# A change to a kernel

A Trainium2 kernel in Tile for eight cores. Each change is traced through the code before it is run; then its result is given, and at the end why.

## The inputs

From the reference program:

~~~python
kernel_name = 'mk_prb_d2_jaxref_r4_36f51a'
~~~

The reference program's inputs, by name, type and shape, before any split over the cores:

~~~text
L0_attn_x: bfloat16 [1, 2048, 512]
L0_attn_wq: bfloat16 [512, 512]
L0_attn_wk: bfloat16 [512, 128]
L0_attn_wv: bfloat16 [512, 128]
L0_attn_wo: bfloat16 [512, 512]
L0_ffn_W_up: bfloat16 [2048, 512]
L0_ffn_W_gate: bfloat16 [2048, 512]
L0_ffn_W_down: bfloat16 [512, 2048]
L1_attn_Wq: bfloat16 [512, 512]
L1_attn_bq: bfloat16 [512]
L1_attn_Wk: bfloat16 [512, 512]
L1_attn_bk: bfloat16 [512]
L1_attn_Wv: bfloat16 [512, 512]
L1_attn_bv: bfloat16 [512]
L1_attn_Wg: bfloat16 [512, 512]
L1_attn_bg: bfloat16 [512]
L1_ffn_Wa: bfloat16 [512, 1536]
L1_ffn_Wp: bfloat16 [512, 512]
L1_ffn_w_std: bfloat16 [16]
L1_ffn_w_rec: bfloat16 [16]
~~~

## The kernel

This version passes the check below. Parts that the changes do not touch are left out, as marked.

~~~python
import math
import ml_dtypes
import numpy as np
import concourse.bass as bass
from concourse import mybir
from concourse.kernels.custom_comms.mesh import (
    tile_mesh_allgather_device,
    tile_mesh_alltoall_device,
)
F32 = mybir.dt.float32
BF = mybir.dt.bfloat16
FH = mybir.dt.float16
# ... lines 13 to 16 left out
GROUPS = [list(range(8))]
# ... lines 18 to 37 left out
def bc(ap, axis, n):
    a = ap.unsqueeze(axis)
    shape = list(a.shape)
    shape[axis] = n
    return a.to_broadcast(shape)
def kernel(tc, ins, outs):
    nc = tc.nc
    out = outs[0]
    x = ins["L0_attn_x"]
    V, S, P, T = nc.vector, nc.scalar, nc.gpsimd, nc.tensor
    eye = np.eye(128, dtype=np.float32)
    idx = np.arange(128)
    upper = (idx[:, None] <= idx[None, :]).astype(np.float32)
    freq = 10000.0 ** (-(np.arange(8, dtype=np.float32) * (2.0 / 16)))
    phase = np.arange(2048, dtype=np.float32)[:, None] * freq[None, :]
    low = np.concatenate([np.arange(64), np.arange(64)])
    mS, mT = np.where(upper.T > 0, 0.0, -1e30), np.where(upper > 0, 0.0, -1e30)
    c_bf = nc.inline_tensor(
        np.concatenate([eye[low], eye[low + 64], mS[low], mS[low + 64], mT[low], mT[low + 64], mS, mT,
                        np.ones((128, 128)), (idx[:, None] == 0) * np.ones((128, 128)), upper], 1).astype(ml_dtypes.bfloat16), name="c_bf")
    c_id = nc.inline_tensor(eye.astype(ml_dtypes.bfloat16), name="c_id")
    c_fh = nc.inline_tensor(eye.astype(np.float16), name="c_fh")
    rope_t = np.repeat(np.stack([np.cos(phase), np.sin(phase)], 1).astype(np.float32), 2, axis=2)
    rope_t = rope_t.reshape(16, 128, 32).transpose(1, 0, 2).reshape(128, 512)
    c_f32 = nc.inline_tensor(
        np.ascontiguousarray(np.concatenate([upper, np.ones((128, 128)), eye, rope_t], 1).astype(np.float32)), name="c_f32")
    from contextlib import ExitStack
    with ExitStack() as es:
        pool = lambda name, bufs: es.enter_context(tc.tile_pool(name=name, bufs=bufs))
        cp = pool("const", 1)
# ... lines 68 to 74 stand in the diff
        ppv = es.enter_context(tc.psum_pool(name="ppv", bufs=1))
        def mm():
            return pmm.tile([128, 512], F32, name="mm")
        def mmh(dt):
            return pmm.tile([128, 4, 128], dt, name="mm")
        cid = cp.tile([128, 128], BF, name="cid")
        cfh = cp.tile([128, 128], FH, name="cfh")
        cbf = cp.tile([128, 1408], BF, name="cbf")
# ... lines 83 to 116 stand in the diff
        nc.sync.dma_start(out=cfh[:], in_=c_fh[:, :])
        idb = cid[:]
        h_e0, h_e1, h_s0, h_s1, h_t0, h_t1, maskS, maskST, onesb, e0, m01 = (cbf[:, i * 128:(i + 1) * 128] for i in range(11))
        idh = cfh[:]
        tri, ones32, id32 = (cf[:, i * 128:(i + 1) * 128] for i in range(3))
        ropet = cf[:, 384:896].rearrange("p (t c f) -> p t c f", t=16, c=2)
        wl = [cp.tile([128, 512], BF, name=f"wl{i}") for i in range(2)]
        for i, nm in enumerate("qkvg"):
            nc.sync.dma_start(out=wl[i // 2][64 * (i % 2):64 * (i % 2) + 64, :], in_=ins["L1_attn_W" + nm][:, :])
        brow = cp.tile([128, 256], BF, name="brow")
        wa = ins["L1_ffn_Wa"].rearrange("(k p) n -> p k n", p=128)
        was = cp.tile([128, 4, 192], BF, name="was")
        for o, w, base_ in ((0, 48, 0), (48, 48, 384), (96, 64, 768), (160, 16, 1280), (176, 16, 1408)):
            nc.sync.dma_start(out=was[:, :, o:o + w], in_=wa[:, :, bass.ds(pid * w + base_, w)])
        wsr = cp.tile([128, 2, 2], BF, name="wsr")
        nc.sync.dma_start(out=wsr[:, 0, :], in_=ins["L1_ffn_w_std"][:].partition_broadcast(128))
        nc.sync.dma_start(out=wsr[:, 1, :], in_=ins["L1_ffn_w_rec"][:].partition_broadcast(128))
        wo = cp.tile([128, 4, 512], BF, name="wo")
        nc.sync.dma_start(out=wo[:], in_=ins["L0_attn_wo"].rearrange("(k p) n -> p k n", p=128))
        wp = cp.tile([128, 4, 512], BF, name="wp")
        nc.sync.dma_start(out=wp[:], in_=ins["L1_ffn_Wp"].rearrange("(k p) n -> p k n", p=128))
        qT0 = [None] * 4
        qT1 = [None] * 4
        kT0 = [cp.tile([128, 512], BF, name=f"kT0_{c}") for c in range(4)]
        v0 = [cp.tile([128, 4, 17], FH, name=f"v0_{c}") for c in range(4)]
        kT1 = [cp.tile([128, 2, 512], BF, name=f"kT1_{c}") for c in range(4)]
        v1 = [cp.tile([128, 4, 2, 33], FH, name=f"v1_{c}") for c in range(4)]
        den = cp.tile([128, 4, 2, 4, 2], F32, name="den")
        mode = {"exact": False}
        qa0 = [cp.tile([128, 4, 4, 64], BF, name=f"qa0_{c}") for c in range(2)] * 2
        ka0 = [cp.tile([128, 4, 2, 64], BF, name=f"ka0_{c}") for c in range(2)] * 2
        qa1 = [cp.tile([128, 4, 2, 128], BF, name=f"qa1_{c}") for c in range(2)] * 2
        ka1 = [cp.tile([128, 4, 2, 128], BF, name=f"ka1_{c}") for c in range(2)] * 2
        for c in range(2):
            P.memset(qa0[c][:], 0.0)
            P.memset(ka0[c][:], 0.0)
            P.memset(ka0[c][:, :, :, 48:49], 1.0)
            if c == 0:
                zer = cp.tile([128, 256], FH, name="zer")
                P.memset(zer[:], 0.0)
                for c_ in range(4):
                    P.memset(v0[c_][:, :, 16:17], 1.0)
        def late_memsets():
            P.memset(brow[:], 0.0)
            for i, nm in enumerate("qkvg"):
                nc.sync.dma_start(out=brow[0:1, 64 * i:64 * i + 64], in_=ins["L1_attn_b" + nm][:].unsqueeze(0))
            for c in range(2):
                P.memset(qa1[c][:], 0.0)
                P.memset(ka1[c][:], 0.0)
                P.memset(ka1[c][:, :, :, 96:97], 1.0)
            for c in range(4):
                P.memset(v1[c][:, :, :, 32:33], 1.0)
            for pc in (1, 2):
                z = 4 - slot(pc + 1)
                P.memset(osnd[pc][:, z:z + 4, :], 0.0)
                P.memset(snds[pc][:, z:z + 4, :], 0.0)
        I32 = mybir.dt.int32
        def ln_stats(src, nm, rs):
            n = len(src)
            st = p2.tile([128, 4, 6], F32, name="bnst")
            mv = p2.tile([128, 4, 2], F32, name="bnmv")
            for t in range(n):
                V.bn_stats(out=st[:, t, :], in_=src[t])
                V.bn_aggr(out=mv[:, t, :], in_=st[:, t, :])
            V.tensor_scalar(nm, mv[:, :n, 0], -1.0, None, ALU.mult)
            ve = p2.tile([128, 4], F32, name="ve")
            V.tensor_scalar(ve[:, :n], mv[:, :n, 1], EPS, None, ALU.add)
            yi = p2.tile([128, 4], I32, name="yi")
            yj = p2.tile([128, 4], I32, name="yj")
            V.tensor_single_scalar(yi[:, :n], ve[:, :n].bitcast(I32), 1, ALU.logical_shift_right)
            V.tensor_scalar(yj[:, :n], yi[:, :n], -1.0, float(0x5F3759DF), ALU.mult, ALU.add)
            y = yj[:, :n].bitcast(F32)
            ta = p2.tile([128, 4], F32, name="ta")
            yb = p2.tile([128, 4], F32, name="yb")
            for dst in (yb[:, :n], rs):
                V.tensor_tensor(ta[:, :n], y, y, ALU.mult)
                V.scalar_tensor_tensor(ta[:, :n], ta[:, :n], -0.5, ve[:, :n], ALU.mult, ALU.mult)
                V.scalar_tensor_tensor(dst, ta[:, :n], 1.5, y, ALU.add, ALU.mult)
# ... lines 195 to 198 left out
        def own_stats():
            ln_stats([xo[:, i, :] for i in range(2)], ost[:, 0:2], ost[:, 2:4])
            tile_mesh_allgather_device(tc, allst[:], ost[:], "R p f -> S p R f", replica_groups=GROUPS, stream="s")
# ... lines 202 to 208 left out
        def shift0(ch, sq, rs, qa):
            ns = p2.tile([128, 4, 5], F32, name="ns0")
            V.tensor_reduce(ns[:], sq[:].rearrange("p t (h d) -> p t h d", h=5), AX.X, ALU.add)
            r2 = p2.tile([128, 4], F32, name="r20")
            V.tensor_tensor(r2[:], rs, rs, ALU.mult)
            V.tensor_tensor(ns[:], ns[:], bc(r2[:], 2, 5), ALU.mult)
            km = p2.tile([128, 1], F32, name="km0")
# ... lines 216 to 218 left out
            kx = cp.tile([1, 1], F32, name=f"kx{ch}")
            V.reduce_max(kx[:], ps[0:1, 0:128], axis=AX.X)
            if ch:
                V.tensor_tensor(kx[:], kx[:], kmax[ch - 1][:], ALU.max)
            kmax[ch] = kx
            ps = mm()
            T.matmul(ps[:, 0:1], lhsT=ones32[0:1, :], rhs=kx[:], start=True, stop=True)
            kb = p2.tile([128, 1], F32, name="kb0")
            V.tensor_copy(kb[:], ps[:, 0:1])
            b2 = p2.tile([128, 4, 4], F32, name="b20")
            V.tensor_scalar(b2[:], ns[:, :, 0:4], kb[:, 0:1], None, ALU.mult)
            bi = p2.tile([128, 4, 4], I32, name="bi0")
            V.tensor_single_scalar(bi[:], b2[:].bitcast(I32), 1, ALU.logical_shift_right)
            bj = p2.tile([128, 4, 4], I32, name="bj0")
            V.tensor_scalar(bj[:], bi[:], float(0x1FBB4F2E), None, ALU.add)
            bb = bj[:].bitcast(F32)
            c1 = p2.tile([128, 4, 4], F32, name="c10")
# ... lines 236 to 242 stand in the diff
                if not mode["exact"]:
                    ln_stats([xc[:, t, :] for t in range(4)], nm, rs)
                    col_sums()
            else:
                s0, hi = (4 * ch) % 8, ch // 2
                nm, rs = allst[:, s0:s0 + 4, hi], allst[:, s0:s0 + 4, 2 + hi]
            qT0[ch] = cp.tile([128, 2, 512], BF, name=f"qT_{ch}")
            xT = p2.tile([128, 4, 512], BF, name="xT")
            for t in range(4):
                ps = mmh(BF)
                for k in range(4):
                    T.transpose(ps[:, k, :], xc[:, t, k * 128:(k + 1) * 128], idb)
                (S.copy if first else V.tensor_copy)(xT[:, :, t * 128:(t + 1) * 128], ps[:])
            ps = mm()
            for t in range(4):
                for k in range(4):
                    T.matmul(ps[:, t * 96:(t + 1) * 96], lhsT=xT[:, k, t * 128:(t + 1) * 128], rhs=wqkv[:, k, :], start=k == 0, stop=k == 3)
            qkv = p2.tile([128, 4, 96], F32, name="qkv")
            for t in range(4):
                V.scalar_tensor_tensor(qkv[:, t, :], csum[:], nm[:, t:t + 1], ps[:, t * 96:(t + 1) * 96], ALU.mult, ALU.add)
            qk = qkv[:, :, 0:80]
            sq = p1.tile([128, 4, 80], F32, name="sq0")
            if not mode["exact"]:
                if first:
                    S.activation(sq[:], qk, ACT.Square)
                else:
                    P.tensor_tensor(sq[:], qk, qk, ALU.mult)
            E = V
            rt = p2.tile([128, 4, 2, 16], F32, name="ropers")
            E.tensor_tensor(rt[:].rearrange("p t c f -> p t (c f)"), ropet[:, ch * 4:ch * 4 + 4].rearrange("p t c f -> p t (c f)"), bc(rs, 2, 32), ALU.mult)
            q5 = qk.rearrange("p t (h d) -> p t h d", h=5)
            t1 = p1.tile([128, 4, 80], F32, name="ropec")
            t2 = p1.tile([128, 4, 80], F32, name="ropes")
            V.tensor_tensor(t1[:].rearrange("p t (h d) -> p t h d", h=5), q5, bc(rt[:, :, 0, :], 2, 5), ALU.mult)
            E.tensor_tensor(t2[:].rearrange("p t (h d) -> p t h d", h=5), q5, bc(rt[:, :, 1, :], 2, 5), ALU.mult)
            rot = p2.tile([128, 4, 80], F32, name="rot")
            rv, c_, s_ = (a[:].rearrange("p t (f c) -> p t f c", c=2) for a in (rot, t1, t2))
            V.tensor_tensor(rv[:, :, :, 0], c_[:, :, :, 0], s_[:, :, :, 1], ALU.subtract)
            V.tensor_tensor(rv[:, :, :, 1], c_[:, :, :, 1], s_[:, :, :, 0], ALU.add)
            qa, ka = qa0[ch], ka0[ch]
            q4 = rot[:, :, 0:64].rearrange("p t (h d) -> p t h d", h=4)
            k4 = rot[:, :, 64:80]
            V.tensor_copy(ka[:, :, 0, 0:16], k4)
            V.tensor_tensor(ka[:, :, 0, 32:48], k4, ka[:, :, 0, 0:16], ALU.subtract)
            E.tensor_copy(ka[:, :, 0, 16:32], ka[:, :, 0, 0:16])
            V.tensor_copy(ka[:, :, 1, 0:48], ka[:, :, 0, 0:48])
            V.tensor_copy(qa[:, :, :, 0:16], q4)
            V.tensor_copy(qa[:, :, :, 32:48], qa[:, :, :, 0:16])
            V.tensor_tensor(qa[:, :, :, 16:32], q4, qa[:, :, :, 0:16], ALU.subtract)
            if mode["exact"]:
                V.memset(qa[:, :, :, 48:49], 0.0)
            else:
                shift0(ch, sq, rs, qa)
                if first:
                    V.memset(qa[:, 0, :, 48:49], 0.0)
            E.tensor_tensor(v0[ch][:, :, 0:16], qkv[:, :, 80:96], bc(rs, 2, 16), ALU.mult)
            for pr in range(2):
                ps = mmh(BF)
                for t in range(4):
                    T.transpose(ps[:, t, :], qa[:, t, 2 * pr:2 * pr + 2, :].rearrange("p h c -> p (h c)"), idb)
                (S.copy if first else V.tensor_copy)(qT0[ch][:, pr, :], ps[:].rearrange("p t r -> p (t r)"))
            ps = mmh(BF)
            for t in range(4):
                T.transpose(ps[:, t, :], ka[:, t].rearrange("p h c -> p (h c)"), idb)
            (S.copy if first else V.tensor_copy)(kT0[ch][:], ps[:].rearrange("p t r -> p (t r)"))
        def first_rows():
            qa = qa0[0]
            for r in range(2):
                rr = slice(r * 64, r * 64 + 64)
                ps = mm()
                for pr in range(2):
                    o = ps[:, pr * 128:pr * 128 + 128]
                    T.matmul(o, lhsT=qT0[0][rr, pr, 0:128], rhs=kT0[0][rr, 0:128], start=True, stop=False)
                    T.matmul(o, lhsT=h_e0[rr, :], rhs=h_s0[rr, :], start=False, stop=False)
                    T.matmul(o, lhsT=h_e1[rr, :], rhs=h_s1[rr, :], start=False, stop=True)
                qd = qa[:, 0].rearrange("p (a r) c -> p a r c", r=2)
                V.tensor_reduce(qd[:, :, r, 48:49], ps[:, 0:256].rearrange("p (a k) -> p a k", a=2), AX.X, ALU.max, negate=True)
            ps = mmh(BF)
# ... lines 321 to 326 stand in the diff
            else:
                heads, qT, kT, vv, qa, vw = 1, qT1, kT1, v1, qa1, 33
            rows = 128 // heads
            mcol = 48 if layer == 0 else 96
            nk = 4 * b + 4
            def kT_ap(r, c):
                return kT[c][r * rows:(r + 1) * rows, :] if layer == 0 else kT[c][:, slab, :]
            if not exact:
                qm = qT[b][:, slab, :]
            else:
                for ti in range(4):
                    for r in range(heads):
                        mp = p4.tile([128, 5], F32, name="mp")
                        n = 0
                        for c in range(b + 1):
                            w = 512 if c < b else 128 * (ti + 1)
                            ps = mm()
                            T.matmul(ps[:, :w], lhsT=qT[b][r * rows:(r + 1) * rows, slab, ti * 128:(ti + 1) * 128], rhs=kT_ap(r, c)[:, :w],
                                     start=True, stop=c < b)
                            if c == b and layer == 1:
                                T.matmul(ps[:, w - 128:w], lhsT=idb, rhs=maskS, start=False, stop=True)
                            if c == b and layer == 0:
                                rr = slice(r * 64, r * 64 + 64)
                                T.matmul(ps[:, w - 128:w], lhsT=h_e0[rr, :], rhs=h_s0[rr, :], start=False, stop=False)
                                T.matmul(ps[:, w - 128:w], lhsT=h_e1[rr, :], rhs=h_s1[rr, :], start=False, stop=True)
                            V.reduce_max(mp[:, n:n + 1], ps[:, :w], axis=AX.X)
# ... lines 353 to 358 stand in the diff
                    T.transpose(ps[:, t, :], src, idb)
                qmt = p2.tile([128, 512], BF, name="qm")
                V.tensor_copy(qmt[:], ps[:].rearrange("p t r -> p (t r)"))
                qm = qmt[:]
# ... lines 363 to 369 left out
            if layer == 0:
                order = list(range(nk)) if exact or b else [1, 2, 3, 0]
                for j in order:
                    d = j - 4 * b
                    pe_mask = exact or j == 0
# ... lines 375 to 381 stand in the diff
                            T.matmul(st[:, r, c0:c0 + 128], lhsT=h_e0[rr, :], rhs=h_t0[rr, :], start=False, stop=False)
                            T.matmul(st[:, r, c0:c0 + 128], lhsT=h_e1[rr, :], rhs=h_t1[rr, :], start=False, stop=True)
                    p_ = pt_pool.tile([128, 2, 512], FH if exact else BF, name="pt")
                    S.activation(p_[:, :, c0:], st[:, :, c0:], ACT.Exp, scale=0.25)
                    if d >= 0 and not pe_mask:
# ... lines 387 to 392 stand in the diff
                    p_ = pt_pool.tile([128, 2, 512], FH, name="pt")
                    for jj in range(2):
# ... lines 395 to 401 stand in the diff
                    if j0 < 4 * b:
# ... lines 403 to 408 stand in the diff
                V.tensor_scalar(rec[:], pv[:, :, :, vw - 1:vw], 1e-30, None, ALU.max)
                V.reciprocal(rec[:], rec[:])
            else:
                V.reciprocal(rec[:], pv[:, :, :, vw - 1:vw])
            V.tensor_tensor(dst, pv[:, :, :, 0:vw - 1], rec[:].to_broadcast([128, 4, heads, vw - 1]), ALU.mult)
        ffn = {}
        PIECE = (0, 0, 1, 2)
        F8 = mybir.dt.float8e4
        def slot(ch):
# ... lines 418 to 424 stand in the diff
            V.memset(sums[:], 0.0)
            for i in range(3):
                junk = p2.tile([128, 1024], BF, name="tmp2k")
                S.activation(junk[:], wraw[:, i * 1024:(i + 1) * 1024], ACT.Abs, accum_out=sums[:, i:i + 1])
            tile_mesh_allgather_device(tc, allsums[:], sums[:], "R p f -> S p R f", replica_groups=GROUPS, stream="s")
        def ffn_weights():
            ps = mm()
            T.matmul(ps[:, 0:32], lhsT=ones32, rhs=allsums[:].rearrange("p r f -> p (r f)"), start=True, stop=True)
            sc = cp.tile([128, 4], F32, name="fsc")
            V.tensor_reduce(sc[:], ps[:, 0:32].rearrange("p (r f) -> p f r", r=8), AX.X, ALU.add)
            V.tensor_scalar(sc[:], sc[:], 1.0 / (2048 * 512), 1e-8, ALU.mult, ALU.add)
            th = cp.tile([128, 2, 4], F32, name="fth")
            V.tensor_scalar(th[:, 0, :], sc[:], 0.5, None, ALU.mult)
            V.tensor_scalar(th[:, 1, :], sc[:], -0.5, None, ALU.mult)
            osc = cp.tile([128, 1], F32, name="osc")
            V.tensor_tensor(osc[:], sc[:, 0:1], sc[:, 1:2], ALU.mult)
            V.tensor_tensor(osc[:], osc[:], sc[:, 2:3], ALU.mult)
            V.tensor_scalar(osc[:], osc[:], 0.5, None, ALU.mult)
            ffn["osc"] = osc
            ffn["hup"] = th[:, 0, 0:1]
            for i in range(3):
                neg = p2.tile([128, 1024], BF, name="tmp2k")
                q = cp.tile([128, 1024], BF, name=f"x1_{i}")
                wf = wraw[:, i * 1024:(i + 1) * 1024]
# ... lines 449 to 467 stand in the diff
                V.tensor_scalar(xn[:], xo[:, i, :], ost[:, i:i + 1], ost[:, 2 + i:3 + i], ALU.add, ALU.mult)
                ps = mmh(FH)
                for k in range(4):
# ... lines 471 to 482 stand in the diff
                    V.scalar_tensor_tensor(sl[:], th[:], 1.0, up[:], ALU.add, ALU.mult)
# ... lines 484 to 496 stand in the diff
        def prep1():
            for i in range(2):
                ps = mmh(BF)
                for k in range(4):
# ... lines 501 to 526 stand in the diff
            of = o_rcv[:].rearrange("p r c -> p (r c)")
            for k in range(4):
                T.transpose(ps[:, k, :], of[:, k * 128:(k + 1) * 128], idh)
            oT = p2.tile([128, 4, 128], FH, name="oT")
            V.tensor_copy(oT[:], ps[:])
            acc = mm()
            for k in range(4):
                T.matmul(acc[:], lhsT=oT[:, k, :], rhs=wo[:, k, :], start=k == 0, stop=k == 3)
            x1[pc] = cp.tile([128, 512], F32, name=f"x1_{pc}")
            V.tensor_tensor(x1[pc][:], base[:, 1 if pc else 0, :], acc[:], ALU.add)
            st = p2.tile([128, 2], F32, name="midst")
            ln_stats([x1[pc][:]], st[:, 0:1], st[:, 1:2])
            xn = p2.tile([128, 512], FH, name="xn")
            V.tensor_scalar(xn[:], x1[pc][:], st[:, 0:1], st[:, 1:2], ALU.add, ALU.mult)
            ps = mmh(FH)
            for k in range(4):
# ... lines 543 to 557 stand in the diff
                for k in range(4):
                    T.matmul(ps[:, 0:448], lhsT=every[:, R, k * 128:(k + 1) * 128], rhs=w1[:, k, :], start=k == 0, stop=False)
                T.matmul(ps[:, 0:256], lhsT=e0, rhs=brow[:], start=False, stop=True)
                (V.tensor_copy if ch < 2 else S.copy)(pr[:, t, :], ps[:, 0:448])
# ... lines 562 to 568 stand in the diff
            for t in range(4):
                first = kv_state["n"] == 0
                T.matmul(cum[:, t * 64:(t + 1) * 64], lhsT=tri, rhs=kv[:, t, :], start=True, stop=first)
# ... lines 572 to 594 stand in the diff
                    ps = mmh(BF)
                    for t in range(4):
                        T.transpose(ps[:, t, :], src[:, t, h, :], idb)
                    (V.tensor_copy if ch < 2 else S.copy)(dst[:, h, :], ps[:].rearrange("p t r -> p (t r)"))
        def tail(pc, rcv):
            ps = mmh(FH)
            for k in range(4):
                T.transpose(ps[:, k, :], rcv[:, 1, 2 * k:2 * k + 2, :].rearrange("p r c -> p (r c)"), idh)
            yT = p2.tile([128, 4, 128], FH, name="oT")
            V.tensor_copy(yT[:], ps[:])
            acc = mm()
# ... lines 606 to 616 stand in the diff
        orcv = [None] * 3
        snds = [cp.tile([128, 8, 128], FH, name=f"snd{pc}") for pc in range(3)]
        rcvs = [None] * 3
# ... lines 620 to 637 stand in the diff
            dall = cp.tile([128, 8], F32, name="dall")
            tile_mesh_allgather_device(tc, dall[:], dmin[:], "R p f -> S p (R f)", replica_groups=GROUPS, stream="s")
            V.tensor_reduce(dmin[:], dall[:], AX.X, ALU.min)
            ps = mm()
# ... lines 642 to 646 left out
            V.tensor_copy(fl[:], dfl[:, 1:2])
            return nc.values_load(fl[0:1, 0:1], min_val=0, max_val=1)
        def run(exact):
            mode["exact"] = exact
# ... lines 651 to 695 stand in the diff
            run(True)
~~~

## The check

Each version is built for the chip and then run in the instruction-level simulator with its race detector on. The run must end, and the outputs must be finite and agree with the reference within bounds. A version can fail by a data race, a semaphore race, a deadlock, NaN or inf, wrong values, a read of memory that it has not written, or a refusal by the build. The simulator fills memory that was never written with NaN and refuses most reads of bytes that still belong to an earlier tile. Tile gives a tile its slot at its first write; tiles of one tag take their slots in the order in which the code first writes them, while other ready work may be reordered; a deadlock over slots is found when the kernel is built.

## Change 1, to the kernel above

~~~diff
--- before.py
+++ after.py
@@ -68,7 +68,7 @@
         p1 = pool("work1", 1)
         p2 = pool("work2", 2)
         p4 = pool("work4", 4)
-        p8 = pool("big", 5)
+        p16 = pool("big", 3)
         pt_pool = pool("pt", 7)
         pst = es.enter_context(tc.psum_pool(name="pst", bufs=2))
         pmm = es.enter_context(tc.psum_pool(name="pmm", bufs=3))
@@ -83,34 +83,34 @@
         cf = cp.tile([128, 896], F32, name="cf")
         wqkv = cp.tile([128, 4, 96], BF, name="wqkv")
         xs = {}
-        def load_x(c2, halves):
-            t = p8.tile([128, 8, 512], BF, name="big8")
-            xr = x[0, c2 * 1024:(c2 + 1) * 1024, :].rearrange("(t p) d -> p t d", p=128)
-            for h in range(halves):
-                w = 8 // halves
-                nc.sync.dma_start(out=t[:, w * h:w * h + w], in_=xr[:, w * h:w * h + w])
-            xs[c2] = t
+        def big(shape, dt):
+            t = p16.tile([128, 8192], dt, name="big16")
+            n = int(np.prod(shape))
+            v = t[:, 0:n]
+            names = "abc"[:len(shape)]
+            return v.rearrange("p (" + " ".join(names) + ") -> p " + " ".join(names), **dict(zip(names, shape)))
+        def load_x(parts):
+            if 0 in parts:
+                xs[0] = big((16, 512), BF)
+            for a, b in ((0, 2), (2, 4), (4, 8), (8, 12), (12, 16)):
+                if a in parts:
+                    nc.sync.dma_start(out=xs[0][:, a:b], in_=x[0, a * 128:b * 128, :].rearrange("(t p) d -> p t d", p=128))
         S.dma_start(out=cid[:], in_=c_id[:, :])
         S.dma_start(out=wqkv[:, :, 0:64], in_=ins["L0_attn_wq"].rearrange("(k p) n -> p k n", p=128))
         S.dma_start(out=wqkv[:, :, 64:80], in_=ins["L0_attn_wk"].rearrange("(k p) n -> p k n", p=128))
         S.dma_start(out=wqkv[:, :, 80:96], in_=ins["L0_attn_wv"].rearrange("(k p) n -> p k n", p=128))
-        xs0 = p8.tile([128, 8, 512], BF, name="big8")
-        xs[0] = xs0
-        xr = x[0, 0:1024, :].rearrange("(t p) d -> p t d", p=128)
-        for h in range(2):
-            nc.sync.dma_start(out=xs0[:, 2 * h:2 * h + 2], in_=xr[:, 2 * h:2 * h + 2])
+        load_x((0, 2))
         nc.sync.dma_start(out=cbf[:], in_=c_bf[:, :])
         S.dma_start(out=cf[:], in_=c_f32[:, :])
         pid = nc.sync.partition_id()
         xo = cp.tile([128, 2, 512], BF, name="xo")
         for i in range(2):
             nc.sync.dma_start(out=xo[:, i, :], in_=x[0, bass.ds(pid * 128 + 1024 * i, 128), :])
-        wraw = p8.tile([128, 3072], BF, name="big8")
+        wraw = cp.tile([128, 3072], BF, name="wraw")
         wup = wraw[:, 0:1024].rearrange("p (a b) -> p a b", a=2)
         wgt = wraw[:, 1024:2048].rearrange("p (a b) -> p a b", a=2)
         wdn = wraw[:, 2048:3072].rearrange("p (a b) -> p a b", a=4)
-        nc.sync.dma_start(out=xs0[:, 4:8], in_=xr[:, 4:8])
-        load_x(1, 2)
+        load_x((4, 8, 12))
         nc.sync.dma_start(out=wup, in_=ins["L0_ffn_W_up"].rearrange("(e p) d -> p e d", p=128))
         nc.sync.dma_start(out=wgt, in_=ins["L0_ffn_W_gate"].rearrange("(e p) d -> p e d", p=128))
         nc.sync.dma_start(out=wdn, in_=ins["L0_ffn_W_down"].rearrange("(k p) e -> p k e", p=128))
@@ -236,7 +236,7 @@
             V.tensor_scalar(c1[:], bb, -1.04, 320.0, ALU.mult, ALU.add)
             V.scalar_tensor_tensor(qa[:, :, :, 48], bb, -0.2, c1[:], ALU.mult, ALU.min)
         def front0(ch):
-            xc = xs[ch // 2][:, 4 * (ch % 2):4 * (ch % 2) + 4, :]
+            xc = xs[0][:, 4 * ch:4 * ch + 4, :]
             first = ch == 0
             if first:
                 nm, rs = st0[:, 0:4], st0[:, 4:8]
@@ -321,6 +321,7 @@
             for pr in range(2):
                 T.transpose(ps[:, pr, :], qa[:, 0, 2 * pr:2 * pr + 2, :].rearrange("p h c -> p (h c)"), idb)
             V.tensor_copy(qT0[0][:, :, 0:128], ps[:, 0:2, :])
+        anchor = {}
         def attn(layer, b, slab, dst, exact=True):
             if layer == 0:
                 heads, qT, kT, vv, qa, vw = 2, qT0, kT0, v0, qa0, 17
@@ -353,6 +354,7 @@
                             n += 1
                         qs = qa[b][:, ti, 2 * slab + r, :] if layer == 0 else qa[b][:, ti, slab, :]
                         V.tensor_reduce(qs[:, mcol:mcol + 1], mp[:, :n], AX.X, ALU.max, negate=True)
+                    yield
                 ps = mmh(BF)
                 for t in range(4):
                     src = qa[b][:, t, 2 * slab:2 * slab + 2, :].rearrange("p h c -> p (h c)") if layer == 0 else qa[b][:, t, slab, :]
@@ -375,7 +377,7 @@
                     c0 = 128 * d if d > 0 else 0
                     st = pst.tile([128, 2, 512], F32, name="st")
                     for r in range(2):
-                        T.matmul(st[:, r, c0:], lhsT=kT_ap(r, j // 4)[:, (j % 4) * 128:(j % 4) * 128 + 128], rhs=qm[r * 64:(r + 1) * 64, c0:], start=True, stop=d < 0 or not pe_mask)
+                        anchor["pe"] = T.matmul(st[:, r, c0:], lhsT=kT_ap(r, j // 4)[:, (j % 4) * 128:(j % 4) * 128 + 128], rhs=qm[r * 64:(r + 1) * 64, c0:], start=True, stop=d < 0 or not pe_mask)
                     if d >= 0 and pe_mask:
                         for r in range(2):
                             rr = slice(r * 64, r * 64 + 64)
@@ -387,6 +389,7 @@
                         V.tensor_tensor(p_[:, :, c0:c0 + 128], p_[:, :, c0:c0 + 128], bc(m01, 1, 2), ALU.mult)
                     for r in range(2):
                         pv_add(j, r, p_[:, r, :], order)
+                    yield
             else:
                 for j0 in range(0, nk, 2):
                     st = pst.tile([128, 2, 512], F32, name="st")
@@ -395,7 +398,7 @@
                         j = j0 + jj
                         d = j - 4 * b
                         c0 = 128 * d if d > 0 else 0
-                        T.matmul(st[:, jj, c0:], lhsT=kT_ap(0, j // 4)[:, (j % 4) * 128:(j % 4) * 128 + 128], rhs=qm[:, c0:], start=True, stop=d < 0)
+                        anchor["pe"] = T.matmul(st[:, jj, c0:], lhsT=kT_ap(0, j // 4)[:, (j % 4) * 128:(j % 4) * 128 + 128], rhs=qm[:, c0:], start=True, stop=d < 0)
                         if d >= 0:
                             T.matmul(st[:, jj, c0:c0 + 128], lhsT=idb, rhs=maskST, start=False, stop=True)
                             S.activation(p_[:, jj, c0:], st[:, jj, c0:], ACT.Exp)
@@ -403,6 +406,7 @@
                         S.activation(p_[:], st[:], ACT.Exp)
                     for jj in range(2):
                         pv_add(j0 + jj, 0, p_[:, jj, :], list(range(nk)))
+                    yield
             rec = p2.tile([128, 4, heads, 1], F32, name=f"rec{layer}")
             if not exact:
                 V.tensor_copy(den[:, b, slab].unsqueeze(3), pv[:, :, :, vw - 1:vw])
@@ -418,7 +422,6 @@
             return (0, 4, 0, 4)[ch]
         allsums = cp.tile([128, 8, 4], F32, name="fsums")
         wq8 = {}
-        wm = cp.tile([128, 6, 512], BF, name="wm")
         base = cp.tile([128, 2, 512], F32, name="base")
         def ffn_sums():
             sums = cp.tile([128, 4], F32, name="fsum")
@@ -449,19 +452,24 @@
                 V.tensor_scalar(neg[:], wf, th[:, 1, i:i + 1], None, ALU.is_lt)
                 V.scalar_tensor_tensor(q[:], wf, th[:, 0, i:i + 1], neg[:], ALU.is_gt, ALU.subtract)
                 ffn[i] = q
-            n = 0
-            for i, e in ((0, 0), (1, 0), (0, 1), (1, 1), (2, 0), (2, 1)):
-                ps = mmh(BF)
-                for k in range(4):
-                    c = e * 512 + k * 128 if i < 2 else k * 256 + e * 128
-                    T.transpose(ps[:, k, :], ffn[i][:, c:c + 128], idb)
-                m_ = wm[:, n, :]
-                n += 1
-                V.tensor_copy(m_, ps[:].rearrange("p k c -> p (k c)"))
-                w8 = p8.tile([128, 8, 512], BF, name="big8")
-                tile_mesh_allgather_device(tc, w8[:], m_, "R p f -> S p R f", replica_groups=GROUPS, stream="w")
-                wq8[i, e] = w8
-        def ffn_rows():
+            wm = cp.tile([128, 3, 1024], BF, name="wraw")
+            for i in range(3):
+                for e in range(2):
+                    ps = mmh(BF)
+                    for k in range(4):
+                        c = e * 512 + k * 128 if i < 2 else k * 256 + e * 128
+                        T.transpose(ps[:, k, :], ffn[i][:, c:c + 128], idb)
+                    V.tensor_copy(wm[:, i, e * 512:(e + 1) * 512], ps[:].rearrange("p k c -> p (k c)"))
+            for i in range(3):
+                wq8[i] = big((8, 1024), BF)
+            with tc.collective(replica_groups=GROUPS, shared_outs=[wq8[0], wq8[1]], sems=1, stream="w") as cc:
+                (recv,) = cc.sems
+                inc = 0
+                for i in range(2):
+                    inc += cc.remote_dma_broadcast_einops(wq8[i], wm[:, i, :], remote_sem=recv, repeat="R p f -> S p R f")
+                cc.wait_inc(recv, inc, acquire=[wq8[0], wq8[1]])
+            tile_mesh_allgather_device(tc, wq8[2], wm[:, 2, :], "R p f -> S p R f", replica_groups=GROUPS, stream="w")
+        def ffn_up():
             xnT = cp.tile([128, 4, 256], FH, name="xnT")
             for i in range(2):
                 xn = p2.tile([128, 512], FH, name="xn")
@@ -471,12 +479,13 @@
                     T.transpose(ps[:, k, :], xn[:, k * 128:(k + 1) * 128], idh)
                 V.tensor_copy(xnT[:, :, i * 128:(i + 1) * 128], ps[:])
             hid = cp.tile([128, 2, 8, 256], BF, name="hid")
+            ffn["hid"] = hid
             for e in range(2):
                 for R in range(0, 8, 2):
                     up = mm()
                     for r in range(2):
                         for k in range(4):
-                            T.matmul(up[:, r * 256:(r + 1) * 256], lhsT=wq8[0, e][:, R + r, k * 128:(k + 1) * 128], rhs=xnT[:, k, :], start=k == 0, stop=k == 3)
+                            T.matmul(up[:, r * 256:(r + 1) * 256], lhsT=wq8[0][:, R + r, e * 512 + k * 128:e * 512 + (k + 1) * 128], rhs=xnT[:, k, :], start=k == 0, stop=k == 3)
                     th = p1.tile([128, 512], F32, name="ftanh")
                     S.activation(th[:], up[:], ACT.Tanh, scale=ffn["hup"])
                     sl = p2.tile([128, 512], F32, name="fsl")
@@ -484,13 +493,15 @@
                     gt = mm()
                     for r in range(2):
                         for k in range(4):
-                            T.matmul(gt[:, r * 256:(r + 1) * 256], lhsT=wq8[1, e][:, R + r, k * 128:(k + 1) * 128], rhs=xnT[:, k, :], start=k == 0, stop=k == 3)
+                            T.matmul(gt[:, r * 256:(r + 1) * 256], lhsT=wq8[1][:, R + r, e * 512 + k * 128:e * 512 + (k + 1) * 128], rhs=xnT[:, k, :], start=k == 0, stop=k == 3)
                     V.tensor_tensor(hid[:, e, R:R + 2].rearrange("p e r -> p (e r)"), sl[:], gt[:], ALU.mult)
+                    yield
+        def ffn_down():
             for i in range(2):
                 dn = mm()
                 for e in range(2):
                     for R in range(8):
-                        T.matmul(dn[:], lhsT=hid[:, e, R, i * 128:(i + 1) * 128], rhs=wq8[2, e][:, R, :], start=R + e == 0, stop=R + e == 8)
+                        T.matmul(dn[:], lhsT=ffn["hid"][:, e, R, i * 128:(i + 1) * 128], rhs=wq8[2][:, R, e * 512:(e + 1) * 512], start=R + e == 0, stop=R + e == 8)
                 V.scalar_tensor_tensor(base[:, i, :], dn[:], ffn["osc"][:, 0:1], xo[:, i, :], ALU.mult, ALU.add)
         w1 = cp.tile([128, 4, 448], BF, name="w1")
         cs1 = cp.tile([128, 2, 32], F32, name="cs1")
@@ -501,26 +512,26 @@
                     T.transpose(ps[:, k, :], wl[i][:, k * 128:(k + 1) * 128], idb)
                 V.tensor_copy(w1[:, :, i * 128:(i + 1) * 128], ps[:])
             ra = cp.tile([128, 2, 2], F32, name="ra")
-            P.tensor_scalar(ra[:, 0, :], wsr[:, 1, :], 0.1, None, ALU.is_gt)
-            P.tensor_scalar(ra[:, 1, :], ra[:, 0, :], -1.0, 1.0, ALU.mult, ALU.add)
+            V.tensor_scalar(ra[:, 0, :], wsr[:, 1, :], 0.1, None, ALU.is_gt)
+            V.tensor_scalar(ra[:, 1, :], ra[:, 0, :], -1.0, 1.0, ALU.mult, ALU.add)
             sq = cp.tile([128, 2, 2], F32, name="sq1")
-            P.tensor_scalar(sq[:], wsr[:], 1e-8, None, ALU.max)
+            V.tensor_scalar(sq[:], wsr[:], 1e-8, None, ALU.max)
             for h in range(2):
                 ql = was[:, :, 160 + 8 * h:168 + 8 * h]
                 kl = was[:, :, 176 + 8 * h:184 + 8 * h]
-                P.tensor_copy(w1[:, :, 256 + 32 * h:280 + 32 * h], was[:, :, 24 * h:24 * h + 24])
-                P.tensor_copy(w1[:, :, 320 + 32 * h:344 + 32 * h], was[:, :, 48 + 24 * h:72 + 24 * h])
+                V.tensor_copy(w1[:, :, 256 + 32 * h:280 + 32 * h], was[:, :, 24 * h:24 * h + 24])
+                V.tensor_copy(w1[:, :, 320 + 32 * h:344 + 32 * h], was[:, :, 48 + 24 * h:72 + 24 * h])
                 t = p1.tile([128, 4, 4, 8], F32, name="seltmp")
-                P.tensor_scalar(t[:, 0], kl, ra[:, 0, h:h + 1], None, ALU.mult)
-                P.tensor_scalar(t[:, 1], ql, ra[:, 1, h:h + 1], None, ALU.mult)
-                P.tensor_scalar(t[:, 2], ql, ra[:, 0, h:h + 1], None, ALU.mult)
-                P.tensor_scalar(t[:, 3], kl, ra[:, 1, h:h + 1], None, ALU.mult)
-                P.tensor_tensor(w1[:, :, 280 + 32 * h:288 + 32 * h], t[:, 0], t[:, 1], ALU.add)
-                P.tensor_tensor(w1[:, :, 344 + 32 * h:352 + 32 * h], t[:, 2], t[:, 3], ALU.add)
+                V.tensor_scalar(t[:, 0], kl, ra[:, 0, h:h + 1], None, ALU.mult)
+                V.tensor_scalar(t[:, 1], ql, ra[:, 1, h:h + 1], None, ALU.mult)
+                V.tensor_scalar(t[:, 2], ql, ra[:, 0, h:h + 1], None, ALU.mult)
+                V.tensor_scalar(t[:, 3], kl, ra[:, 1, h:h + 1], None, ALU.mult)
+                V.tensor_tensor(w1[:, :, 280 + 32 * h:288 + 32 * h], t[:, 0], t[:, 1], ALU.add)
+                V.tensor_tensor(w1[:, :, 344 + 32 * h:352 + 32 * h], t[:, 2], t[:, 3], ALU.add)
                 isq = 1.0 / math.sqrt(32.0)
                 for (o, a, w) in ((0, 0, 24), (24, 1, 8)):
-                    P.tensor_scalar(cs1[:, h, o:o + w], sq[:, a, h:h + 1].to_broadcast([128, w]), isq, None, ALU.mult)
-            P.tensor_copy(w1[:, :, 384:448], was[:, :, 96:160])
+                    V.tensor_scalar(cs1[:, h, o:o + w], sq[:, a, h:h + 1].to_broadcast([128, w]), isq, None, ALU.mult)
+            V.tensor_copy(w1[:, :, 384:448], was[:, :, 96:160])
         x1 = {}
         def mid(pc, o_rcv):
             ps = mmh(FH)
@@ -543,15 +554,15 @@
                 T.transpose(ps[:, k, :], xn[:, k * 128:(k + 1) * 128], idh)
             mine = p2.tile([128, 512], FH, name="xn1mine")
             V.tensor_copy(mine[:], ps[:].rearrange("p k r -> p (k r)"))
-            every = p8.tile([128, 8, 512], FH, name="big8")
-            tile_mesh_allgather_device(tc, every[:], mine[:], "R p f -> S p R f", replica_groups=GROUPS, stream="a")
+            every = big((8, 512), FH)
+            tile_mesh_allgather_device(tc, every, mine[:], "R p f -> S p R f", replica_groups=GROUPS, stream="a")
             return every
         kvacc = cp.tile([128, 64], F32, name="kvacc")
         kv_state = {"n": 0}
         def front1(ch, every):
             snd = snds[PIECE[ch]]
             qT1[ch] = cp.tile([128, 2, 512], BF, name=f"qT_{ch}")
-            pr = p8.tile([128, 4, 448], F32, name="big8")
+            pr = p1.tile([128, 4, 448], F32, name="pr1")
             for t in range(4):
                 R = slot(ch) + t
                 ps = mm()
@@ -562,7 +573,7 @@
             th = p2.tile([128, 4, 64], F32, name="gth")
             S.activation(th[:], pr[:, :, 192:256], ACT.Tanh, scale=0.5)
             kv = p2.tile([128, 4, 64], F32, name="kv")
-            P.tensor_tensor(kv[:], pr[:, :, 64:128], pr[:, :, 128:192], ALU.mult)
+            V.tensor_tensor(kv[:], pr[:, :, 64:128], pr[:, :, 128:192], ALU.mult)
             u = p2.tile([128, 4, 64], F32, name="gu")
             V.scalar_tensor_tensor(u[:], th[:], 1.0, pr[:, :, 0:64], ALU.add, ALU.mult)
             cum = mm()
@@ -572,23 +583,23 @@
                 if not first:
                     T.matmul(cum[:, t * 64:(t + 1) * 64], lhsT=ones32, rhs=kvacc[:], start=False, stop=True)
                 if first:
-                    P.tensor_copy(kvacc[:], kv[:, t, :])
+                    V.tensor_copy(kvacc[:], kv[:, t, :])
                 else:
-                    P.tensor_tensor(kvacc[:], kvacc[:], kv[:, t, :], ALU.add)
+                    V.tensor_tensor(kvacc[:], kvacc[:], kv[:, t, :], ALU.add)
                 kv_state["n"] += 1
             s0 = slot(ch)
             V.scalar_tensor_tensor(snd[:, s0:s0 + 4, 0:64], cum[:, 0:256].rearrange("p (t c) -> p t c", t=4), 0.5, u[:], ALU.mult, ALU.mult)
-            P.tensor_copy(v1[ch][:, :, :, 0:32], pr[:, :, 384:448].rearrange("p t (h d) -> p t h d", h=2))
+            V.tensor_copy(v1[ch][:, :, :, 0:32], pr[:, :, 384:448].rearrange("p t (h d) -> p t h d", h=2))
             qs = p2.tile([128, 4, 2, 32], F32, name="qs1")
             V.tensor_tensor(qs[:], pr[:, :, 256:320].rearrange("p t (h d) -> p t h d", h=2), bc(cs1[:], 1, 4), ALU.mult)
             qa, ka = qa1[ch], ka1[ch]
             q, k = qs[:], pr[:, :, 320:384].rearrange("p t (h d) -> p t h d", h=2)
             V.memset(qa[:, :, :, 96:97], 0.0)
             V.tensor_copy(qa[:, :, :, 0:32], q)
-            P.tensor_copy(qa[:, :, :, 64:96], qa[:, :, :, 0:32])
+            V.tensor_copy(qa[:, :, :, 64:96], qa[:, :, :, 0:32])
             V.tensor_tensor(qa[:, :, :, 32:64], q, qa[:, :, :, 0:32], ALU.subtract)
             V.tensor_copy(ka[:, :, :, 0:32], k)
-            P.tensor_copy(ka[:, :, :, 32:64], ka[:, :, :, 0:32])
+            V.tensor_copy(ka[:, :, :, 32:64], ka[:, :, :, 0:32])
             V.tensor_tensor(ka[:, :, :, 64:96], k, ka[:, :, :, 0:32], ALU.subtract)
             for src, dst in ((qa, qT1[ch]), (ka, kT1[ch])):
                 for h in range(2):
@@ -606,11 +617,11 @@
             for k in range(4):
                 T.matmul(acc[:], lhsT=yT[:, k, :], rhs=wp[:, k, :], start=k == 0, stop=k == 3)
             res = p2.tile([128, 8, 64], F32, name="tmp2k")
-            P.tensor_tensor(res[:], x1[pc][:].rearrange("p (r c) -> p r c", r=8), rcv[:, 0], ALU.add)
+            V.tensor_tensor(res[:], x1[pc][:].rearrange("p (r c) -> p r c", r=8), rcv[:, 0], ALU.add)
             fo = p2.tile([128, 512], BF, name="xn1mine")
             V.tensor_tensor(fo[:], res[:].rearrange("p r c -> p (r c)"), acc[:], ALU.add)
-            fin = p8.tile([128, 8, 512], BF, name="big8")
-            tile_mesh_allgather_device(tc, fin[:], fo[:], "R p f -> S p R f", replica_groups=GROUPS, stream="a")
+            fin = big((8, 512), BF)
+            tile_mesh_allgather_device(tc, fin, fo[:], "R p f -> S p R f", replica_groups=GROUPS, stream="a")
             r0, n, s0 = ((0, 8, 0), (1024, 4, 0), (1536, 4, 4))[pc]
             nc.sync.dma_start(out=out[0, r0:r0 + 128 * n, :].rearrange("(r p) d -> p r d", p=128), in_=fin[:, s0:s0 + n, :])
         osnd = [cp.tile([128, 8, 64], FH, name=f"osnd{pc}") for pc in range(3)]
@@ -620,18 +631,23 @@
         def l0_attn(ch):
             s0 = slot(ch)
             for pr in range(2):
-                attn(0, ch, pr, osnd[PIECE[ch]][:, s0:s0 + 4, 32 * pr:32 * pr + 32].rearrange("p t (h d) -> p t h d", h=2), exact=mode["exact"])
+                yield from attn(0, ch, pr, osnd[PIECE[ch]][:, s0:s0 + 4, 32 * pr:32 * pr + 32].rearrange("p t (h d) -> p t h d", h=2), exact=mode["exact"])
         def l0_exchange(pc):
             orcv[pc] = p2.tile([128, 8, 64], FH, name="orcv")
             tile_mesh_alltoall_device(tc, orcv[pc][:], osnd[pc][:], replica_groups=GROUPS, stream="a")
         def l1_attn(ch):
             s0 = slot(ch)
             for h in range(2):
-                attn(1, ch, h, snds[PIECE[ch]][:, s0:s0 + 4, 64 + 32 * h:96 + 32 * h].unsqueeze(2))
+                yield from attn(1, ch, h, snds[PIECE[ch]][:, s0:s0 + 4, 64 + 32 * h:96 + 32 * h].unsqueeze(2))
         def l1_out(pc):
             rcvs[pc] = p2.tile([128, 2, 8, 64], FH, name="rcv")
             tile_mesh_alltoall_device(tc, rcvs[pc][:], snds[pc][:], "R p S (a c) -> S p a R c", sizes={"a": 2}, replica_groups=GROUPS, stream="a")
-            tail(pc, rcvs[pc])
+        def adv(g, n=1000):
+            for _ in range(n):
+                if next(g, g) is g:
+                    break
+        def behind():
+            return tc.issue_after(anchor["pe"].ins)
         def flag_of():
             dmin = cp.tile([128, 1], F32, name="dmin")
             V.tensor_reduce(dmin[:], den[:].rearrange("p a b c d -> p (a b c d)"), AX.X, ALU.min)
@@ -651,45 +667,77 @@
             kv_state["n"] = 0
             fast = not exact
             if exact:
-                load_x(0, 2)
-                load_x(1, 2)
+                load_x((0, 2, 4, 8, 12))
             front0(0)
             if fast:
                 first_rows()
                 own_stats()
                 late_memsets()
-            l0_attn(0)
+            a0, a1, a2, a3 = (l0_attn(c) for c in range(4))
+            b0, b1, b2, b3 = (l1_attn(c) for c in range(4))
+            adv(a0)
+            front0(1)
             if fast:
                 ffn_sums()
-            front0(1)
+            adv(a1, 2)
+            front0(2)
             if fast:
-                ffn_weights()
-            front0(2)
-            l0_attn(1)
+                with behind():
+                    ffn_weights()
+            adv(a1)
             l0_exchange(0)
+            front0(3)
+            adv(a2, 4)
             if fast:
-                ffn_rows()
                 prep1()
-            ev0 = mid(0, orcv[0])
-            front0(3)
-            l0_attn(2)
+                up = ffn_up()
+                for _ in range(8):
+                    adv(a2, 2)
+                    with behind():
+                        adv(up, 1)
+                adv(up)
+            adv(a2)
             l0_exchange(1)
-            front1(0, ev0)
-            front1(1, ev0)
-            ev1 = mid(1, orcv[1])
-            l0_attn(3)
+            adv(a3, 2)
+            if fast:
+                with behind():
+                    ffn_down()
+            adv(a3, 2)
+            with behind():
+                ev0 = mid(0, orcv[0])
+            adv(a3, 4)
+            with behind():
+                ev1 = mid(1, orcv[1])
+            adv(a3, 4)
+            with behind():
+                front1(0, ev0)
+            adv(a3, 6)
+            with behind():
+                front1(1, ev0)
+            adv(a3, 8)
+            with behind():
+                front1(2, ev1)
+            adv(a3)
             l0_exchange(2)
-            l1_attn(0)
-            front1(2, ev1)
-            ev2 = mid(2, orcv[2])
-            l1_attn(1)
+            adv(b0)
+            with behind():
+                ev2 = mid(2, orcv[2])
+            adv(b1)
             l1_out(0)
-            front1(3, ev2)
-            l1_attn(2)
+            adv(b2, 8)
+            with behind():
+                front1(3, ev2)
+            adv(b2)
+            with behind():
+                tail(0, rcvs[0])
             l1_out(1)
             flag = flag_of() if fast else None
-            l1_attn(3)
+            adv(b3, 11)
+            with behind():
+                tail(1, rcvs[1])
+            adv(b3)
             l1_out(2)
+            tail(2, rcvs[2])
             return flag
         flag = run(False)
         with tc.If(flag > 0):
~~~

### Trace

1. The hunks in order.
- Pools: "big" goes from 5 bufs of 8 KiB to 3 bufs of 16 KiB, tag "big16".
- Loads: `big()` and `load_x(parts)` make one x tile, and `wraw` moves to the const pool.
- `front0` indexes `xs[0][:, 4 * ch:4 * ch + 4, :]`.
- `attn` becomes a generator with `yield` after each step, and `anchor["pe"]` keeps a matmul.
- FFN: `wm` takes tag "wraw", there are three gathered tiles `wq8[0..2]`, and up and down are split.
- `prep1`, `front1` and `tail`: several P operations become V operations, `pr` becomes p1 tag "pr1", and `every` and `fin` come from `big()`.
- `l0_attn` and `l1_attn` use `yield from`, and `l1_out` loses `tail`.
- `run` gets a new order of attention, front, mid, FFN and tail work, with `behind()` edges.

2. Space. "big" goes from 5*8 = 40 KiB to 3*16 = 48 KiB per partition. `pr1` adds 4*448*4 = 7168 bytes. The 6 KiB `wm` goes, and the 6 KiB `wraw` enters const. Growth is about 15 KiB. Several tiles and pools stand in omitted lines, so the total cannot be formed. A refusal for space stays a small open risk.

3. Slots of "big16". First writes in the fast run come in this order: xs[0], wq8[0], wq8[1], wq8[2], ev0, ev1, ev2, fin0, fin1, fin2.
- wq8[2] is the fourth tile, so it needs the slot of xs[0], whose last reader is `front0(3)`. That call is traced after `ffn_weights()`. Does the gather hold up `front0(3)`? `front0(3)` reads xs[0], allst, wqkv, csum, kmax[2] and the constants, among others, and nothing that it reads comes from wq8[2]. Ready work may pass the gather, so no cycle shows.
- ev0 and ev1 need the slots of wq8[0] and wq8[1]. These are last read in `ffn_up`, which `adv(up)` finishes before `mid(0)`.
- ev2 takes the slot of wq8[2], last read in `ffn_down`, before `mid(0)`.
- fin0 comes after `front1(1, ev0)`, fin1 after `front1(2, ev1)`, fin2 after `front1(3, ev2)`.
In the exact run xs, ev0 and ev1 fill the three slots and ev2 follows `front0(3)`. This closes.

4. Tag "wraw". `wm` first writes after the transposes of `ffn[i]`, and the last reads of the old `wraw` are the `is_lt` and `is_gt` lines, earlier in `ffn_weights`. The copies `wm[:, i, e * 512:(e + 1) * 512]` cover all 3*1024 columns before the sends. For i = 0, 1 the up and gate layout `e * 512 + k * 128` matches the order of the transposes. For i = 2, `wq8[2][:, R, e * 512:(e + 1) * 512]` is the e half that `w8` of (2, e) held. This closes.

5. Loads. `load_x((0, 2))` fills t = 0..3 and `(4, 8, 12)` fills 4..15. `front0(ch)` reads 4ch..4ch+3, so chunk 3 reads 12..15, which have been written. Closed.

6. P to V moves. `V.tensor_copy(qa[:, :, :, 64:96], qa[:, :, :, 0:32])` and its neighbours are plain SBUF operations. The Trainium skill's SBUF page lets VectorE read and write SBUF, and its Vector page asks for a wait between dependent same-engine operations, which Tile inserts. Closed.

7. Interleaving of the generators. In layer 0 fast mode a2 yields 12 times per slab, 24 in all. `adv(a2, 4)` plus eight `adv(a2, 2)` take 20, and `adv(a2)` ends it. a3 yields 32 times, and the steps 2+2+4+4+6+8 = 26 come before `adv(a3)`. Only one attention generator is open at a time: a1 ends before a2 starts, a2 before a3, a3 before b0. So the single-buffered `ppv` has one user at a time as far as the printed order goes. Closed.

8. Shared tag `qT_{ch}` in const, one buffer: `qT1[ch]` must follow the last read of `qT0[ch]`. `front1(0)`, `front1(1)` and `front1(2)` run inside a3, where a0, a1 and a2 are complete, and a3 itself reads only `qT0[3]`. `front1(3)` comes after `adv(a3)`. Closed. The x1_{i} tag likewise: ffn[i] is last read in the transposes, before `mid(i)`.

9. The staging tiles that chunks share. `qa0 = [... for c in range(2)] * 2`, so qa0[2] is qa0[0] and qa0[3] is qa0[1]. Does a reordered `front0` overwrite a tile still needed? In exact mode `attn(0, b, ...)` reads `qa[b]`. `front0(2)` follows `adv(a0)`, and `front0(3)` follows the complete `adv(a1)`. Layer 0 closes.

10. The same question for layer 1: `qa1 = [cp.tile([128, 4, 2, 128], BF, name=f"qa1_{c}") for c in range(2)] * 2`. The diff leaves this line alone, so qa1[2] is the same tile as qa1[0]. `l1_attn` calls `attn(1, ch, h, ...)` without `exact`, and the signature is `exact=True`, in the fast run too. Hence attention takes the else branch: `V.tensor_reduce(qs[:, mcol:mcol + 1], mp[:, :n], ...)` writes column 96 of `qa[b][:, ti, slab, :]`, and then `src = ... qa[b][:, t, slab, :]` is transposed into `qmt`, which becomes `qm`.

11. The new order by hand.
- `front1(0, ev0)` writes chunk 0's queries into qa1[0] and copies them to qT1[0].
- `front1(1, ev0)` fills qa1[1].
- `front1(2, ev1)`, still inside a3, runs `V.tensor_copy(qa[:, :, :, 0:32], q)` and the two writes at 64:96 and 32:64 with qa = qa1[2], which is qa1[0]. All 96 query columns now hold chunk 2.
- Then `adv(b0)`: the maxima `mp` come from `qT[b]` = qT1[0], the right queries, but `qm` is transposed from qa1[0], chunk 2's queries.
The old order had `l1_attn(0)` before `front1(2, ev1)`, so the tile was still chunk 0's there.

12. Could Tile's dependency tracking restore the old contents? It orders accesses as traced. The traced order is write chunk 0, write chunk 2, read, so it orders the read after the second write. No race or missing wait appears, only another chunk's data. The bytes belong to the same live tile and have been written, so no read is refused.

13. Effect. For rows 0 to 511 `st` holds k·q of rows 1024 to 1535, minus the maxima of the true rows, under the causal mask of chunk 0. The denominator column is normalised the same way, so a wrong shift cancels, but the weights belong to other queries. b0 writes this to `snds[0]`, and `tail(0)` multiplies it with `wp` and adds it to the output of those rows. Heads and cores all share the fault. `p_` is FH, so a score above the stale maximum by more than about 11 would overflow; the size of the scores does not appear here, so NaN or inf stays only possible.

14. The other chunks. `adv(b1)` reads qa1[1], and `front1(3)` comes after it, inside b2. b2 reads qa1[2], which still holds chunk 2, and rewrites column 96 in its own pass; qT1[2] was copied while that column was zero. `ka1` is shared too, but is read only inside `front1`. Chunk 0 alone is hit.

15. Ranking. The overwritten query tile is met on every schedule, in the fast run and in the exact run, since both trace the same order. Space (step 2) and overflow to inf (step 13) are only possible. The forecast is finite but wrong values in the first 512 rows.

Verdict before the run: it gives wrong values (chance of passing: 4 in 100).

### Result

The version was refused by the build.

~~~text
ValueError: Not enough space for pool "pt" with 14 kb per partition, max_allocated=0 in MemoryType.SB. There was 1.1875 kb per partition left
Pool allocated at kernel.py:77
~~~

## Trying a fix

Pool "pt" needs 7 buffers of 2 KiB, the 14 kb named; 1.1875 kb was left, so 12.8125 KiB is missing. The change adds 8 KiB in "big" (48 against 40) and 7 KiB for `pr` in "work1"; `wraw` in const replaces the old 6 KiB `wm`. The repair must free at least 12.8125 KiB. `wraw`, `wm`, the 8 KiB `hid` and `pr` are live one after another: `wm` is last read by its sends, `hid` in `ffn_down`, and `pr` starts in `front1(0, ev0)`. One const tag of 8 KiB replaces 6 + 8 + 7 = 21 KiB and frees 13, keeping the three gathered tiles and all "pt" buffers. Step 11's overwrite of `qa1[0]` is a second fault; `front1(2, ev1)` must follow `adv(b0)`, since a third tile would cost 2 KiB.

~~~diff
--- before.py
+++ after.py
@@ -479,5 +479,5 @@
                     T.transpose(ps[:, k, :], xn[:, k * 128:(k + 1) * 128], idh)
                 V.tensor_copy(xnT[:, :, i * 128:(i + 1) * 128], ps[:])
-            hid = cp.tile([128, 2, 8, 256], BF, name="hid")
+            hid = cp.tile([128, 2, 8, 256], BF, name="wraw")
             ffn["hid"] = hid
             for e in range(2):
@@ -563,5 +563,5 @@
             snd = snds[PIECE[ch]]
             qT1[ch] = cp.tile([128, 2, 512], BF, name=f"qT_{ch}")
-            pr = p1.tile([128, 4, 448], F32, name="pr1")
+            pr = cp.tile([128, 4, 448], F32, name="wraw")
             for t in range(4):
                 R = slot(ch) + t
@@ -715,10 +715,9 @@
             with behind():
                 front1(1, ev0)
-            adv(a3, 8)
-            with behind():
-                front1(2, ev1)
             adv(a3)
             l0_exchange(2)
             adv(b0)
+            with behind():
+                front1(2, ev1)
             with behind():
                 ev2 = mid(2, orcv[2])
~~~

The total falls by 13 KiB, leaving 0.1875 KiB beside "pt". `hid` now waits for the sends of `wm`, the last of which waits for `front0(3)` to free the x tile; `front0(3)` needs nothing from `hid`, so no cycle shows. `pr` waits for `ffn_down`, traced earlier. Chunk 0's attention reads `qa1[0]` before chunk 2 fills it. The main risks are the thin space margin and an unseen fault in the new collective. Chance of passing: 72 in 100.

The patched version passed the check.

The passing run confirms that the freed bytes suffice and that the retained slots build without deadlock; the patched version was not run on a chip. The patch cures the refusal. It gives up `front1(2, ev1)` inside `a3`, and `hid` now waits for the sends of `wm`. Step 11's overwrite rests on the trace, since no run tested that hunk alone. The other aliased chunks need no printed line mended.

## Why change 1 failed

Where, as here, the tiles give only shape, dtype and name, with no `offset=` or count of their own, a pool reserves its buffer count times the largest tile of each tag, for as long as it is open (here the whole kernel), whether or not the tiles live at once; the build's allocator decides the case. Before the change `pr` and `wraw` borrowed "big8" slots that the gathered tiles used too, so neither needed bytes of its own, and "big" was 8 KiB smaller.

On a chip. The build refuses this version, so no program exists and nothing reaches a chip.

The trace in hindsight. Step 2 went wrong. It found the growth of about 15 KiB, then wrote "the total cannot be formed" and left a refusal as "a small open risk". But the const, work, big and pt pools are all declared in printed lines with their buffer counts, and a lower bound suffices.

Printed tiles alone give about 100,320 bytes in const, 13,568 in `p1`, 2*22,784 in `p2` for tiles of 512 bytes and up, 49,152 in "big" and 14,336 in "pt": 222,944 bytes. The Trainium skill's SBUF page gives about 208 KiB usable, so the printed code is already about 10,000 bytes over.

Step 15 then ranked wrong values, which need a program, above a refusal that comes first. Steps 10 to 13 read a real aliasing of `qa1[2]` with `qa1[0]`, but the build never let it show. Step 3 holds: the patched version keeps the wait of `wq8[2]` for the slot of `xs[0]`, and it built and passed.

To carry over. When a change enlarges pool slots and gives a formerly shared tile its own tag, add up the printed tiles as a lower bound against the usable SBUF before tracing values. Missing small tiles can only raise that bound.
